# A change to a kernel

A Trainium2 kernel in raw Bass. Each change is traced through the code before it is run; then its result is given, and at the end why.

## The kernel

This version passes the check below. Parts that the changes do not touch are left out, as marked.

~~~python
import concourse.bass as bass
from concourse import mybir
from contextlib import ExitStack
def cond_resid_kernel(nc, x, subject, language, tau, wn2, bn2, blend, zx, zy, zr, l0_w, l0_b,
                      l1_w1, l1_b1, l1_w2, l1_b2, l1_gamma, l1_beta, tau_ctx, wg, bg, wn1, bn1,
                      wsoma, bsoma, wtemp, btemp, wout, l2_gamma, l2_beta, out):
    f32, f32r, bf16, i32 = mybir.dt.float32, mybir.dt.float32r, mybir.dt.bfloat16, mybir.dt.int32
    ALU, ACT, AX = mybir.AluOpType, mybir.ActivationFunctionType, mybir.AxisListType
    P = 128
    NB, T, C = x.shape
    NS = l0_w.shape[0]
    NL, _, H1 = l1_w1.shape
    D = tau.shape[0]
    HN = wn1.shape[1]
    CC = C // P
    Q = 8
    NK = T // Q
    KG = P // D
    NG = NK // KG
    QUAD = 32
    EPS = 1e-5
    W_TILES = [(0,), (1, 7), (2, 6), (3, 5), (4,)]
    NW = len(W_TILES)
    assert T == P and D == QUAD and C == 512 and H1 == P and HN == P and NL <= QUAD and NS <= QUAD
    with ExitStack() as ctx:
        def sb(name, shape, dt=f32):
            return ctx.enter_context(nc.sbuf_tensor(name, shape, dt))
        def sem(name):
            return ctx.enter_context(nc.semaphore(name))
        wg_r = sb("wg_r", [P, 2, 2 * CC, C], f32r)
        wsoma_r = sb("wsoma_r", [P, 2, CC, C], f32r)
        wn1_r = sb("wn1_r", [P, 2, CC, HN], f32r)
# ... lines 33 to 39 stand in the diff
        PART_ROW = (0, 2 * QUAD, 3 * QUAD)
        TB = {}
        at = 0
        for name, width in (("b0", C), ("b2", C), ("bg", C), ("bsoma", C),
                            ("btemp", C), ("b1", H1), ("bn1", HN)):
            TB[name] = (at, width)
            at += width
        tables = sb("tables", [P, at], bf16)
# ... lines 48 to 51 left out
        ones = sb("ones", [P, P], bf16)
        subj_hot = sb("subj_hot", [P, NB], bf16)
# ... lines 54 to 57 left out
        neigh = sb("neigh", [P, P])
        decay = sb("decay", [P, NK, D])
        spread = sb("spread", [P, KG, Q])
        blend_n = sb("blend_n", [P, C])
        vj = sb("vj", [P, Q, C], f32r)
        ctx_decay = sb("ctx_decay", [P, CC, T])
        gamma2 = sb("gamma2", [P, C])
        beta2 = sb("beta2", [P, C])
        zt = sb("zt", [P, NB, 4])
        zb = sb("zb", [P, 2, 4])
        bn2_c = sb("bn2_c", [P, 1])
        lo_rows = sb("lo_rows", [P, 1])
        scal = sb("scal", [P, 3])
        ids_sb = sb("ids_sb", [1, 2, NB], i32)
# ... lines 72 to 81 stand in the diff
        work = sb("work", [P, n_work])
# ... lines 83 to 99 stand in the diff
        st_c, mv_c, rs_c = sm[:, 16:22], sm[:, 24:26], sm[:, 28:31]
        prep = [n_table]
        def scratch(width, dt=f32):
            v = work[:, prep[0]:prep[0] + width]
# ... lines 104 to 116 stand in the diff
        e_j_f, p_f, alpha_j, alpha_ctx = scratch(Q), scratch(1), scratch(Q), scratch(1)
# ... lines 118 to 129 stand in the diff
        bank = [ctx.enter_context(nc.psum_tensor(f"bank{i}", [P, C], f32)) for i in range(8)]
        B_XG, B_C, B_A1, B_MOD, B_WG, B_R0, B_A2, B_R1 = bank
        h1_ps, h1T_ps, mt_ps, mn_ps = (B_MOD[:, 0:HN], B_MOD[:, P:2 * P], B_MOD[:, 2 * P:3 * P],
# ... lines 133 to 136 left out
        raw_loaded = [sem(f"raw_loaded_{n}") for n in ("wg_x", "wg_ctx", "wsoma", "wtemp", "wout")]
        wn1_loaded = sem("wn1_loaded")
        hi_made = sem("hi_made")
        lo_made = sem("lo_made")
        lo_made_pool = sem("lo_made_pool")
# ... lines 142 to 162 left out
        vj_lo = sem("vj_lo")
# ... lines 164 to 166 left out
        S = {n: sem(n) for n in ("x_loaded", "w0_loaded", "w1_loaded", "w2_loaded", "gamma_loaded", "beta_loaded",
                                 "out_stored")}
        names = """subj_set lang_set zb_set mix_set
            xT_turned xT_ready l0_done x1_ready x1T_turned x1T_ready h_done h_ready hT_turned hT_ready
            l1_done y_ready st1_ready mv1_ready ve1_ready rs1_ready nm1_ready n1_ready
            ng1_ready xb_ready x2_ready x2T_turned ctx_ready x2hi_ready x2lo_ready ctxhi_ready ctxlo_ready
# ... lines 173 to 179 stand in the diff
        def transfers(b, par):
            return 8 * b + 16 - 8 * par
        def live(b):
            return not isinstance(b, int) or 0 <= b < NB
        def past(b, n):
            return not isinstance(b, int) or b >= n
        def first(i):
            return isinstance(i, int) and i == -2
        def steps(engine, step):
# ... lines 189 to 192 left out
                step(i + 1, 1)
            for i in (NB - 2, NB - 1):
# ... lines 195 to 201 stand in the diff
        ACC_AT = {j: n for n, j in enumerate(j for js in W_TILES for j in js if j)}
        block = ctx.enter_context(nc.Block())
        @block.sync
# ... lines 205 to 214 stand in the diff
                load_matrix(1)
                for dst, src in ((idr[:, 0], subject), (idr[:, 1], language), (zraw[:, 0], zx), (zraw[:, 1], zy), (zraw[:, 2], zr)):
                    sp.dma_start(dst, src.partition_broadcast(P)).then_inc(const2_loaded, 16)
                sp.dma_start(wn1_raw, wn1.rearrange("(a p) h -> p a h", p=P)).then_inc(wn1_loaded, 16)
                load_matrix(2)
# ... lines 220 to 231 stand in the diff
                    if past(b, 1):
                        sp.wait_ge(S["h_done"], b)
                    sp.dma_start(w1_t[:, :, :], l1_w1[bass.ds(l_id, 1)].rearrange("l (a p) h -> p (l a) h", p=P)).then_inc(S["w1_loaded"], 16)
                    if past(b, 1):
                        sp.wait_ge(S["l1_done"], b)
                    sp.dma_start(w2_t[:, :], l1_w2[bass.ds(l_id, 1)].rearrange("l h c -> (l h) c")).then_inc(S["w2_loaded"], 16)
                    if past(b, 1):
                        sp.wait_ge(S["ng1_ready"], b)
                    sp.dma_start(gamma_t[:, :], l1_gamma[bass.ds(l_id, 1)].rearrange("l c -> (l c)").partition_broadcast(P)).then_inc(S["gamma_loaded"], 16)
                    if past(b, 1):
                        sp.wait_ge(S["x2_ready"], b)
# ... lines 243 to 248 stand in the diff
                def step(i, par):
                    if live(i + 2):
# ... lines 251 to 253 left out
                steps(sp, step)
                store_row(NB - 1)
                sp.wait_ge(S["out_stored"], 16 * NB)
        @block.gpsimd
        def _(pool):
            g_ = nc.gpsimd
            g_.memset(ident[:, :], 0.0).then_inc(pool_done, 1)
# ... lines 261 to 279 left out
            for n, value in enumerate((-0.5, EPS, -1.0)):
                g_.memset(scal[:, n:n + 1], value).then_inc(pool_done, 1)
            g_.memset(neigh[:, :], 0.0).then_inc(pool_done, 1)
# ... lines 283 to 290 left out
            def late_constants():
                pool.wait_ge(raw_decay, 2)
                g_.affine_select(out=decay[:, :, :], in_=decay[:, :, :], compare_op=ALU.is_ge, fill=0.0, base=-1,
                                 pattern=[[Q, NK], [0, D]], channel_multiplier=-1).then_inc(pool_done, 1)
                g_.affine_select(out=spread[:, :, :], in_=spread[:, :, :], compare_op=ALU.is_ge, fill=0.0, base=0,
                                 pattern=[[-D, KG], [0, Q]], channel_multiplier=1).then_inc(pool_done, 1)
                pool.wait_ge(pool_done, N_POOL - 1)
                g_.affine_select(out=spread[:, :, :], in_=spread[:, :, :], compare_op=ALU.is_ge, fill=0.0, base=D - 1,
                                 pattern=[[D, KG], [0, Q]], channel_multiplier=-1).then_inc(pool_done, 1)
                pool.wait_ge(pool_done, N_POOL)
                pool.wait_ge(S["lang_set"], 1)
# ... lines 302 to 314 stand in the diff
                at_ = 0
                for j in W_TILES[w]:
                    n = NK * (Q - j)
                    dst = pj[:, 0].rearrange("p (a t) -> p a t", a=CC)[:, :, NK * j:T]
                    src = pj[:, 1 + w % 2, at_:at_ + CC * n].rearrange("p (a t) -> p a t", a=CC)
                    if ACC_AT[j] or past(B, 1):
                        pool.wait_ge(S["acc_ready"], (Q - 1) * B + ACC_AT[j])
                    g_.tensor_tensor(dst, dst, src, ALU.add).then_inc(S["acc_ready"], 1)
                    at_ += CC * n
            def rstd(par_mv, par_rs, n, b):
# ... lines 325 to 328 left out
                g_.tensor_tensor(par_rs[:, 2:3], par_mv[:, 0:1], scal[:, 2:3], ALU.mult).then_inc(S[f"ve{n}_ready"], 1)
                pool.wait_ge(S[f"ve{n}_ready"], b + 1)
                g_.tensor_tensor(par_rs[:, 1:2], par_rs[:, 0:1], scal[:, 0:1], ALU.pow).then_inc(S[f"rs{n}_ready"], 1)
                pool.wait_ge(S[f"rs{n}_ready"], b + 1)
                g_.tensor_tensor(par_rs[:, 2:3], par_rs[:, 2:3], par_rs[:, 1:2], ALU.mult).then_inc(S[f"nm{n}_ready"], 1)
            def step(i, par):
                A, B, Cr = i + 2, i + 1, i
                if live(A):
                    if past(A, 1):
                        pool.wait_ge(S["l0_done"], A)
                    g_.tensor_copy(subj_rows[:, :], subj_hot[:, bass.ds(A, 1)].to_broadcast([P, T])).then_inc(S["subj_set"], 1)
                    if past(A, 1):
                        pool.wait_ge(S["l1_done"], A)
# ... lines 342 to 347 stand in the diff
                        pool.wait_ge(S["x3_ready"], B - 1)
                    g_.tensor_tensor(x2b[:, 1 - par], x2, beta2[:, :], ALU.add).then_inc(S["x2b_ready"], 1)
                    pool.wait_ge(S["ctxhi_ready"], B + 1)
                    g_.tensor_tensor(ctxh[:, 1], ctxT, ctxh[:, 0].bitcast(f32), ALU.subtract).then_inc(S["ctxlo_ready"], 1)
                if live(Cr):
                    if past(Cr, 2):
                        pool.wait_ge(S["fin_ready"], Cr - 1)
                    g_.tensor_copy(zb[:, par], zt[:, bass.ds(Cr, 1), :].rearrange("p a z -> p (a z)")).then_inc(S["zb_set"], 1)
                    pool.wait_ge(S["zb_set"], Cr + 1)
                    if past(Cr, 1):
                        pool.wait_ge(S["lap_done"], Cr)
                    g_.tensor_tensor(mixt, neigh[:, :], zb[:, par, 1:2].to_broadcast([P, P]), ALU.mult).then_inc(S["mix_set"], 1)
                    g_.tensor_tensor(mixi, ident[:, :], zb[:, par, 0:1].to_broadcast([P, P]), ALU.mult).then_inc(S["mix_set"], 1)
                    pool.wait_ge(S["mix_set"], 3 * Cr + 2)
                    g_.tensor_tensor(mix, mixt, mixi, ALU.add).then_inc(S["mix_set"], 1)
                if live(B):
                    pool.wait_ge(S["ghi_ready"], B + 1)
                    g_.tensor_tensor(gh[:, 1], g, gh[:, 0].bitcast(f32), ALU.subtract).then_inc(S["glo_ready"], 1)
                    for w in range(1, NW - 1):
                        add_terms(B, w)
                if live(A):
                    pool.wait_ge(S["beta_loaded"], 16 * (A + 1))
                    pool.wait_ge(S["x1_ready"], A + 1)
                    g_.tensor_tensor(xb, xb, x1, ALU.add).then_inc(S["xb_ready"], 1)
# ... lines 372 to 375 left out
                if live(Cr):
                    pool.wait_ge(S["n2_ready"], Cr + 1)
                    g_.tensor_tensor(x3, x3, gamma2[:, :], ALU.mult).then_inc(S["ng2_ready"], 1)
                    pool.wait_ge(S["ng2_ready"], Cr + 1)
                    g_.tensor_tensor(x3, x3, x2b[:, par], ALU.add).then_inc(S["x3_ready"], 1)
# ... lines 381 to 386 stand in the diff
                    add_terms(B, NW - 1)
            steps(pool, step)
        @block.scalar
        def _(act):
            a_ = nc.scalar
# ... lines 392 to 398 left out
                    act.dma_start(work[0:src.shape[0], o:o + w], src).then_inc(rows_loaded, 16)
            def hi_parts(n):
# ... lines 401 to 407 stand in the diff
            a_.activation(wn1_r[:, 0], wn1_raw, ACT.Copy).then_inc(wn1_hi, 1)
            hi_parts(2)
            act.wait_ge(const_loaded, N_CONST * 16)
            a_.activation(wn2_t[:, :].rearrange("p (r d) -> p r d", r=KG), wn2_raw.unsqueeze(1).to_broadcast([P, KG, D]), ACT.Copy).then_inc(wn1_hi, 1)
            a_.activation(lnat2, lnat, ACT.Abs).then_inc(achain, 1)
            act.wait_ge(achain, 1)
            a_.activation(lnat2, lnat2, ACT.Exp, scale=-1.0).then_inc(achain, 1)
            act.wait_ge(achain, 2)
            a_.activation(lnat2, lnat2, ACT.Ln, bias=1.0).then_inc(achain, 1)
            hi_parts(3)
            act.wait_ge(blend_shift, 1)
            a_.activation(bl_t, bl_t, ACT.Exp).then_inc(blend_exp, 1)
            act.wait_ge(expo_ready, 1)
            a_.activation(decay[:, :, :], decay[:, :, :], ACT.Exp).then_inc(raw_decay, 1)
# ... lines 422 to 427 stand in the diff
                for j in range(Q):
                    act.wait_ge(vj_full, j + 1)
                    a_.activation(vj[:, j], vtmp[:, j % 2], ACT.Copy).then_inc(vj_hi, 1)
            def step(i, par):
                A, B, Cr = i + 2, i + 1, i
                if live(B):
                    act.wait_ge(S["ctx_ready"], B + 1)
# ... lines 435 to 440 stand in the diff
                        act.wait_ge(S["h1T_turned"], B)
                    a_.activation(h1, h1_ps, ACT.Gelu).then_inc(S["h1_ready"], 1)
                if live(Cr):
# ... lines 444 to 449 stand in the diff
                if live(B):
                    act.wait_ge(S["h1T_turned"], B + 1)
                    if past(B, 1):
                        act.wait_ge(S["mod_done"], B)
# ... lines 454 to 464 stand in the diff
                        act.wait_ge(S["m_ready"], B)
                    a_.activation(mt, mt_ps, ACT.Tanh, bias=bn2_c[:, :], scale=0.5).then_inc(S["mt_ready"], 1)
# ... lines 467 to 472 stand in the diff
                    act.wait_ge(S["sgT_turned"], Cr + 1)
                    if past(Cr, 1):
                        act.wait_ge(S["out_done"], Cr)
                    a_.activation(sgh[:, 0], B_C[:, :], ACT.Copy).then_inc(S["sgT_ready"], 1)
                if live(B):
                    act.wait_ge(S["gT_turned"], B + 1)
                    if past(B, 1):
                        act.wait_ge(S["p_ready"], NW * B)
                    a_.activation(gT.rearrange("p (a q k) -> p a q k", a=CC, q=Q),
                                  B_XG[:, :].rearrange("p (a k q) -> p a q k", a=CC, q=Q), ACT.Copy).then_inc(S["gT_ready"], 1)
                    act.wait_ge(S["amat_ready"], B + 1)
                    if past(B, 1):
                        act.wait_ge(S["state_done"], NG * B)
# ... lines 486 to 497 stand in the diff
                        act.wait_ge(S["hT_turned"], A)
                    a_.activation(h, B_A1[:, 0:H1], ACT.Relu).then_inc(S["h_ready"], 1)
                if live(A):
# ... lines 501 to 503 left out
                    a_.activation(hT, B_A1[:, H1:2 * H1], ACT.Copy).then_inc(S["hT_ready"], 1)
                if live(Cr):
# ... lines 506 to 512 stand in the diff
                    a_.activation(x3, B_C[:, :], ACT.Identity, scale=rs_c[:, 1:2], bias=rs_c[:, 2:3]).then_inc(S["n2_ready"], 1)
                if live(A):
                    act.wait_ge(S["nm1_ready"], A + 1)
                    if past(A, 1):
                        act.wait_ge(S["x2_ready"], A)
# ... lines 518 to 523 stand in the diff
                if live(A):
                    act.wait_ge(S["x2T_turned"], A + 1)
                    if past(A, 1):
                        act.wait_ge(S["soma_done"], A)
                    a_.activation(x2h[:, 0], B_XG[:, :], ACT.Copy).then_inc(S["x2hi_ready"], 1)
                if live(B):
                    act.wait_ge(S["spread_done"], NG * (B + 1))
                    if live(A):
                        act.wait_ge(S["h_done"], A + 1)
                    if past(B, 1):
                        act.wait_ge(S["tn_turned"], B)
# ... lines 535 to 542 stand in the diff
        def _(dve):
            v_ = nc.vector
            v_.memset(work[0:QUAD, 0:n_table], 0.0).then_inc(rows_zeroed, 1)
            done = [0]
            def link(ins):
                ins.then_inc(dchain, 1)
                done[0] += 1
                dve.wait_ge(dchain, done[0])
            def lo_parts(n):
# ... lines 552 to 558 stand in the diff
            link(v_.memset(tables[QUAD:2 * QUAD, :], 0.0))
            lo_parts(0)
            lo_parts(1)
            dve.wait_ge(rows_loaded, 7 * 16)
            for part in range(3):
                rows = slice(PART_ROW[part], PART_ROW[part] + QUAD)
                if part:
                    before = slice(PART_ROW[part - 1], PART_ROW[part - 1] + QUAD)
                    link(v_.tensor_tensor(work[rows, 0:n_table], work[before, 0:n_table], tables[before, :], ALU.subtract))
                link(v_.tensor_copy(tables[rows, :], work[rows, 0:n_table]))
            dve.wait_ge(wn1_hi, 1)
            link(v_.tensor_tensor(wn1_r[:, 1], wn1_raw, wn1_r[:, 0].bitcast(f32), ALU.subtract))
# ... lines 571 to 588 left out
            v_.tensor_tensor(bl_t, bl_ps, bl_m.unsqueeze(2).to_broadcast([P, CC, D]), ALU.subtract).then_inc(blend_shift, 1)
# ... lines 590 to 592 left out
            for r in range(KG):
                v_.tensor_tensor(bl_rep[:, :, r], bl_t, bl_m.unsqueeze(2).to_broadcast([P, CC, D]), ALU.mult).then_inc(blend_soft, 1)
# ... lines 595 to 600 left out
            link(v_.tensor_scalar(decay[:, :, :], e_decay, 0.0, None, ALU.max))
            link(v_.tensor_tensor(decay[:, :, :], decay[:, :, :],
                                  lnat[:, 0:D].unsqueeze(1).to_broadcast([P, NK, D]), ALU.mult))
# ... lines 604 to 606 left out
            dve.wait_ge(achain, 5)
            link(v_.tensor_scalar(ctx_decay[:, :, :], ctx_decay[:, :, :], alpha_ctx, None, ALU.mult))
# ... lines 609 to 621 stand in the diff
                v_.bn_stats(st, src).then_inc(S[f"st{n}_ready"], 1)
                dve.wait_ge(S[f"st{n}_ready"], b + 1)
# ... lines 624 to 632 left out
            def chunk_terms(B, w):
                dve.wait_ge(S["w_done"], NW * B + w + 1)
                if w == 0:
                    if past(B, 1):
                        dve.wait_ge(S["temp_ready"], B)
# ... lines 638 to 643 stand in the diff
                    n = NK * (Q - j)
                    cols = slice(at_, at_ + CC * n)
                    ins = v_.tensor_tensor(pj[:, slot, cols].rearrange("p (a t) -> p a t", a=CC),
                                           ring[(w + 1) % 2][:, cols].rearrange("p (a t) -> p a t", a=CC),
                                           gT.rearrange("p (a t) -> p a t", a=CC)[:, :, 0:n], ALU.mult)
                    at_ += CC * n
# ... lines 650 to 655 stand in the diff
                    if past(Cr, 1):
                        dve.wait_ge(S["gate_done"], Cr)
                    v_.tensor_tensor(tempT.rearrange("p (a k q) -> p a k q", a=CC, q=Q),
                                     B_C[:, :].rearrange("p (a k q) -> p a k q", a=CC, q=Q),
# ... lines 660 to 668 stand in the diff
                    dve.wait_ge(S["m_ready"], B + 1)
                    v_.tensor_scalar(msh[:, :], m, lo_rows[:, :], None, ALU.mult).then_inc(S["msh_ready"], 1)
                    dve.wait_ge(S["msh_ready"], B + 1)
                    v_.tensor_tensor(ms[:, :].rearrange("p (q k) -> p q k", q=Q), m.rearrange("p (k q) -> p q k", q=Q),
                                     msh[:, :].bitcast(f32).rearrange("p (k q) -> p q k", q=Q), ALU.subtract).then_inc(S["ms_ready"], 1)
                    dve.wait_ge(S["tg_ready"], B + 1)
                    v_.scalar_tensor_tensor(g, g, 1.0, x2, ALU.add, ALU.mult).then_inc(S["g_ready"], 1)
                if live(Cr):
                    dve.wait_ge(S["sgT_ready"], Cr + 1)
                    v_.tensor_tensor(sgh[:, 1], B_C[:, :], sgh[:, 0].bitcast(f32), ALU.subtract).then_inc(S["sgTlo_ready"], 1)
                if live(B):
# ... lines 680 to 682 left out
                    v_.tensor_tensor(amat.rearrange("p (k d) -> p k d", d=D), decay[:, :, :],
                                     mn_ps[:, 0:D].unsqueeze(1).to_broadcast([P, NK, D]), ALU.mult).then_inc(S["amat_ready"], 1)
                if live(B):
                    dve.wait_ge(S["gT_ready"], B + 1)
                    chunk_terms(B, 0)
                    dve.wait_ge(S["amathi_ready"], B + 1)
                    v_.tensor_tensor(amath[:, 1], amat, amath[:, 0].bitcast(f32), ALU.subtract).then_inc(S["amatlo_ready"], 1)
# ... lines 690 to 692 left out
                if live(A):
                    dve.wait_ge(S["l0_done"], A + 1)
# ... lines 695 to 697 left out
                    v_.tensor_tensor(x1, B_A2[:, :], x_sb, ALU.add).then_inc(S["x1_ready"], 1)
                if first(i):
                    late_constants(1)
                if live(B):
                    for w in range(2, NW - 1):
                        chunk_terms(B, w)
                if live(Cr):
                    dve.wait_ge(S["out_done"], Cr + 1)
                    stats(B_C[:, :], st_c, 2, Cr)
# ... lines 707 to 713 stand in the diff
                if live(A):
                    dve.wait_ge(S["y_ready"], A + 1)
                    stats(y, st_a, 1, A)
                if live(B):
                    chunk_terms(B, NW - 1)
# ... lines 719 to 723 left out
                if first(i):
                    dve.wait_ge(pool_done, N_POOL)
                    dve.wait_ge(vj_lo, Q)
                    dve.wait_ge(lo_made, CC * 4)
                    dve.wait_ge(lo_made_pool, CC)
                    dve.wait_ge(wn1_hi, 2)
                if live(A):
                    dve.wait_ge(S["n1_ready"], A + 1)
                    dve.wait_ge(S["gamma_loaded"], 16 * (A + 1))
                    v_.tensor_tensor(n1, n1, gamma_t[:, :], ALU.mult).then_inc(S["ng1_ready"], 1)
# ... lines 734 to 738 left out
                    v_.tensor_tensor(x2, n1, xb, ALU.add).then_inc(S["x2_ready"], 1)
# ... lines 740 to 742 left out
                if live(A):
                    dve.wait_ge(S["x2hi_ready"], A + 1)
                    v_.tensor_tensor(x2h[:, 1], B_XG[:, :], x2h[:, 0].bitcast(f32), ALU.subtract).then_inc(S["x2lo_ready"], 1)
# ... lines 746 to 751 stand in the diff
                    dve.wait_ge(S["lap_done"], Cr + 1)
                    dve.wait_ge(S["nb_ready"], Cr + 1)
                    dve.wait_ge(S["nbe_ready"], Cr + 1)
# ... lines 755 to 762 stand in the diff
        def _(pe):
            mm = nc.tensor.matmul
            def turn(dst, src, n=CC):
                for a in range(n):
                    ins = nc.tensor.transpose(dst[:, a * P:(a + 1) * P], src[:, a * P:(a + 1) * P], ident[:, :])
                return ins
            def whole(dst, lhs, rhs, blocks=range(CC), start=False):
                for a in blocks:
                    ins = mm(dst, lhs[:, a * P:(a + 1) * P], rhs[:, a], start=(start and a == 0), stop=(a == CC - 1))
                return ins
            def split_hi(dst, lhs, rhs, first=0, blocks=range(CC), start=False):
                for a in blocks:
                    for part in range(2):
                        ins = mm(dst, lhs[0][:, a * P:(a + 1) * P], rhs[:, part, first + a],
                                 start=(start and a + part == 0), stop=False)
                return ins
            def split_lo(dst, lhs, rhs, first=0, blocks=range(CC), stop=False):
                for a in blocks:
                    ins = mm(dst, lhs[1][:, a * P:(a + 1) * P], rhs[:, 0, first + a], start=False, stop=(stop and a == CC - 1))
                return ins
            def split(dst, lhs, rhs, first=0, blocks=range(CC), stop=False):
# ... lines 784 to 789 stand in the diff
            for a in range(CC):
                ins = nc.tensor.transpose(bank[2][:, a * D:(a + 1) * D], bl_raw[0:D, a * P:(a + 1) * P], ident[0:D, 0:D])
            ins.then_inc(blend_turned, 1)
            pe.wait_ge(blend_soft, KG)
            for a in range(CC):
                ins = nc.tensor.transpose(bank[3][:, a * P:(a + 1) * P], bl_rep[:, a].rearrange("p r d -> p (r d)"), ident[:, :])
            ins.then_inc(blend_back, 1)
            pe.wait_ge(tables_ready, 1)
            def chunk_weights(B, w):
# ... lines 799 to 802 left out
                if w >= 2:
                    pe.wait_ge(S["p_ready"], NW * B + w - 1)
# ... lines 805 to 807 left out
                for j in W_TILES[w]:
                    n = NK * (Q - j)
                    for a in range(CC):
                        ins = mm(ring[(1 + w) % 2][:, at_ + a * n:at_ + (a + 1) * n], vj[:, j, a * P:(a + 1) * P],
# ... lines 812 to 814 left out
            def state(B, s_):
# ... lines 816 to 821 left out
                for a_part, g_part in ((0, 0), (0, 1), (1, 0)):
                    ins = mm(state_bank[s_][:, :], amath[:, a_part, s_ * P:(s_ + 1) * P], gh[:, g_part],
                             start=(a_part + g_part == 0), stop=(a_part == 1))
                ins.then_inc(S["state_done"], 1)
            def soma_part(B, blocks):
                if blocks[0] == 0:
                    mm(B_MOD[:, :], ones[:, :], table("bsoma"), start=True, stop=False)
                ins = split(B_MOD[:, :], x2_parts, wsoma_r, blocks=blocks, stop=True)
                if blocks[-1] == CC - 1:
                    ins.then_inc(S["soma_done"], 1)
            def spread_states(B):
                pe.wait_ge(S["u_ready"], NG * (B + 1))
                for s_ in range(NG):
                    ins = mm(B_WG[s_ * QUAD:(s_ + 1) * QUAD, :], spread[:, :, :].rearrange("p k q -> p (k q)"), u[:, s_],
                             start=True, stop=True, tile_position=(0, s_ * QUAD))
                    ins.then_inc(S["spread_done"], 1)
            def step(i, par):
# ... lines 839 to 855 left out
                if live(Cr):
# ... lines 857 to 860 left out
                    split_lo(B_C[:, :], temp_parts, wtemp_r, stop=True).then_inc(S["gate_done"], 1)
                if live(B):
                    pe.wait_ge(S["h1_ready"], B + 1)
                    nc.tensor.transpose(h1T_ps, h1, ident[:, :]).then_inc(S["h1T_turned"], 1)
                if live(A):
# ... lines 866 to 868 left out
                    turn(B_A1, x_sb).then_inc(S["xT_turned"], 1)
                if live(B):
                    pe.wait_ge(S["ctxhi_ready"], B + 1)
                    pe.wait_ge(S["ctxlo_ready"], B + 1)
                    split(B_WG[:, :], ctx_parts, wg_r, CC, range(2))
                    pe.wait_ge(S["h1T_ready"], B + 1)
                    mm(mt_ps, wn2_t[:, :], h1T, start=True, stop=True).then_inc(S["mod_done"], 1)
                    split(B_WG[:, :], ctx_parts, wg_r, CC, range(2, CC), stop=True).then_inc(S["wg_done"], 1)
                if live(Cr):
                    pe.wait_ge(S["sg_ready"], Cr + 1)
                    turn(B_C, sg).then_inc(S["sgT_turned"], 1)
                if live(B):
# ... lines 881 to 899 stand in the diff
                        chunk_weights(B, a - 2)
                if live(Cr):
                    pe.wait_ge(S["sgTlo_ready"], Cr + 1)
                    split_hi(B_C[:, :], sg_parts, wout_r, blocks=(0, 1), start=True)
                if live(B):
                    chunk_weights(B, 2)
                if live(A):
                    pe.wait_ge(S["x1_ready"], A + 1)
                    turn(B_A1, x1).then_inc(S["x1T_turned"], 1)
                if live(Cr):
                    split_hi(B_C[:, :], sg_parts, wout_r, blocks=(2, 3))
                if live(B):
                    chunk_weights(B, 3)
                if live(A):
# ... lines 914 to 917 left out
                    whole(B_A1[:, 0:H1], actT, w1_t).then_inc(S["h_done"], 1)
# ... lines 919 to 977 left out
~~~

## The check

Each version is built for the chip and then run in the instruction-level simulator with its race detector on. The run must end, and the outputs must be finite and agree with the reference within bounds. A version can fail by a data race, a semaphore race, a deadlock, NaN or inf, wrong values, a read of memory that it has not written, or a refusal by the build. The simulator fills memory that was never written with NaN and refuses most reads of bytes that still belong to an earlier tile.

## Change 1, to the kernel above

~~~diff
--- before.py
+++ after.py
@@ -33,7 +33,8 @@
         wtemp_r = sb("wtemp_r", [P, 2, CC, C], f32r)
         wout_r = sb("wout_r", [P, 2, CC, C], f32r)
         wn2_t = sb("wn2_t", [P, P])
-        w0_t = sb("w0_t", [P, CC, C])
+        w0_land = sb("w0_land", [P, CC // 2, C])
+        w0_r = sb("w0_r", [P, 2, CC, C], f32r)
         w1_t = sb("w1_t", [P, CC, H1])
         w2_t = sb("w2_t", [P, C])
         gamma_t = sb("gamma_t", [P, C])
@@ -72,10 +73,10 @@
         n_work = 0
         plan = {}
         for name, width in (("actT", C), ("x1", C), ("h", H1), ("hT", H1), ("y", C),
-                            ("n1", C), ("xb", C), ("x2", C), ("ctxT", C), ("g", C), ("gT", C), ("h1", HN),
+                            ("xb", C), ("x2", C), ("h1", HN),
                             ("h1T", HN), ("mt", T), ("m", T), ("pj", 3 * C),
                             ("u", NG * C), ("tempT", C), ("soma", C),
-                            ("x3", C), ("x2b", 2 * C), ("sq", C), ("nb", C), ("fin", C),
+                            ("x3", C), ("x2b", 2 * C), ("nb", C),
                             ("mix", P), ("mixt", P), ("mixi", P), ("small", 64), ("x", C)):
             plan[name] = (n_work, width)
             n_work += width
@@ -83,17 +84,22 @@
         def buf(name):
             o, w = plan[name]
             return work[:, o:o + w]
-        x_sb, fin = buf("x"), buf("fin")
-        actT, x1, h, hT, y, n1, xb, x2 = (buf(n) for n in ("actT", "x1", "h", "hT", "y", "n1", "xb", "x2"))
-        ctxT, g, gT, h1, h1T, mt, m = (buf(n) for n in ("ctxT", "g", "gT", "h1", "h1T", "mt", "m"))
+        x_sb = buf("x")
+        actT, x1, h, hT, y, xb, x2 = (buf(n) for n in ("actT", "x1", "h", "hT", "y", "xb", "x2"))
+        n1 = y
+        h1, h1T, mt, m = (buf(n) for n in ("h1", "h1T", "mt", "m"))
         pj = buf("pj").rearrange("p (w c) -> p w c", w=3)
         u = buf("u").rearrange("p (a c) -> p a c", a=NG)
         tempT, soma, x3 = (buf(n) for n in ("tempT", "soma", "x3"))
         amat = u[:, NG - 1]
         tn = actT
         sg = tempT
+        gT = tempT
+        g = soma
+        ctxT = pj[:, 2]
         x2b = buf("x2b").rearrange("p (a c) -> p a c", a=2)
-        sq, nb = buf("sq"), buf("nb")
+        nb = buf("nb")
+        sq, fin = x3, nb
         mix, mixt, mixi = buf("mix"), buf("mixt"), buf("mixi")
         sm = buf("small")
         st_a, mv_a, rs_a = sm[:, 0:6], sm[:, 8:10], sm[:, 12:15]
@@ -104,13 +110,16 @@
             prep[0] += width
             assert prep[0] <= plan["small"][0]
             return v.bitcast(dt) if dt is not f32 else v
-        raw = scratch(3 * CC * C).rearrange("p (s a c) -> p s a c", s=3, a=CC)
+        raw = scratch(2 * CC * C).rearrange("p (s a c) -> p s a c", s=2, a=CC)
         lnat, lnat2 = scratch(D + 2), scratch(D + 2)
         zraw = scratch(3 * NB).rearrange("p (z b) -> p z b", z=3)
         idr = scratch(2 * NB, i32).rearrange("p (z b) -> p z b", z=2)
         idf = scratch(2 * NB).rearrange("p (z b) -> p z b", z=2)
-        wn1_raw, wn2_raw, bl_raw = scratch(CC * HN).rearrange("p (a h) -> p a h", a=CC), scratch(D), scratch(C)
-        e_decay = scratch(NK * D, i32).rearrange("p (k d) -> p k d", k=NK)
+        wn1_raw, wn2_raw = scratch(CC * HN).rearrange("p (a h) -> p a h", a=CC), scratch(D)
+        early = scratch(2 * C)
+        e_decay = early[:, 0:NK * D].bitcast(i32).rearrange("p (k d) -> p k d", k=NK)
+        bl_raw = early[:, C:2 * C]
+        vtmp = early.rearrange("p (s c) -> p s c", s=2)
         e_spread = scratch(Q * KG, i32).rearrange("p (k q) -> p k q", q=Q)
         e_spread_f = scratch(Q * KG).rearrange("p (k q) -> p k q", q=Q)
         e_j, e_p = scratch(Q, i32), scratch(1, i32)
@@ -118,12 +127,12 @@
         bl_m = scratch(CC)
         bl_t = scratch(CC * D).rearrange("p (a d) -> p a d", a=CC)
         bl_rep = scratch(CC * KG * D).rearrange("p (a r d) -> p a r d", a=CC, r=KG)
-        vtmp = scratch(2 * C).rearrange("p (s c) -> p s c", s=2)
         x2h = sb("x2h", [P, 2, C], f32r)
         ctxh = sb("ctxh", [P, 2, C], f32r)
         temph = sb("temph", [P, 2, C], f32r)
         sgh = ctxh
         gh = temph
+        xh = temph
         amath = sb("amath", [P, 2, C], f32r)
         ms = sb("ms", [P, T], f32r)
         msh = sb("msh", [P, T], f32r)
@@ -173,7 +182,7 @@
             h1_done h1_ready h1T_turned h1T_ready mod_done mt_ready m_ready msh_ready ms_ready mn_turned
             amat_ready wg_done tg_ready g_ready gT_turned gT_ready w_done p_ready acc_ready soma_done
             soma_ready state_done u_ready spread_done tn_ready tn_turned temp_ready x2b_ready gate_done gate_ready sg_ready
-            temphi_ready templo_ready sgTlo_ready ghi_ready glo_ready amathi_ready amatlo_ready
+            temphi_ready templo_ready sgTlo_ready ghi_ready glo_ready xTlo_ready w0hi_ready w0lo_ready amathi_ready amatlo_ready
             sgT_turned sgT_ready out_done st2_ready mv2_ready ve2_ready rs2_ready nm2_ready n2_ready
             ng2_ready x3_ready sq_ready nb_ready nbe_ready lap_done lap_ready fin_ready""".split()
         S.update({n: sem(n) for n in names})
@@ -195,7 +204,7 @@
                 step(i, i % 2)
         MATRICES = [(wg[0:C], wg_r[:, :, 0:CC], 1.0), (wg[C:2 * C], wg_r[:, :, CC:2 * CC], 1.0),
                     (wsoma, wsoma_r, 1.0), (wtemp, wtemp_r, 1.0), (wout, wout_r, 0.5)]
-        BY_POOL = 3
+        BY_POOL = 2
         N_CONST = 8
         N_CONST2 = 5
         N_POOL = 6 + 4 + 3
@@ -205,10 +214,13 @@
         def _(sp):
             with nc.allow_non_contiguous_dma(reason="small constant rows and columns"):
                 def load_matrix(n):
-                    if n >= 3:
-                        sp.wait_ge(hi_made, CC * (n - 2))
-                        sp.wait_ge(lo_made, CC * (n - 2))
-                    sp.dma_start(raw[:, n % 3], MATRICES[n][0].rearrange("(a p) c -> p a c", p=P)).then_inc(raw_loaded[n], 16)
+                    if n >= 2:
+                        sp.wait_ge(hi_made, CC * (n - 1))
+                        if n - 2 == BY_POOL:
+                            sp.wait_ge(lo_made_pool, CC)
+                        else:
+                            sp.wait_ge(lo_made, CC * (n - 1))
+                    sp.dma_start(raw[:, n % 2], MATRICES[n][0].rearrange("(a p) c -> p a c", p=P)).then_inc(raw_loaded[n], 16)
                 sp.dma_start(ids_sb[0:1, 0, :], subject.rearrange("(a b) -> a b", a=1)).then_inc(ids_loaded, 16)
                 sp.dma_start(ids_sb[0:1, 1, :], language.rearrange("(a b) -> a b", a=1)).then_inc(ids_loaded, 16)
                 load_matrix(0)
@@ -220,12 +232,16 @@
                 load_matrix(3)
                 load_matrix(4)
                 sp.wait_ge(ids_loaded, 2 * 16)
+                def load_w0(b, half, s_id):
+                    if half or past(b, 1):
+                        sp.wait_ge(S["w0hi_ready"], 2 * b + half)
+                        sp.wait_ge(S["w0lo_ready"], 2 * b + half)
+                    blocks = slice(half * P * CC // 2, (half + 1) * P * CC // 2)
+                    sp.dma_start(w0_land[:, :, :], l0_w[bass.ds(s_id, 1), blocks].rearrange("s (a p) c -> p (s a) c", p=P)).then_inc(S["w0_loaded"], 16)
                 def load_row(b):
                     s_id = sp.value_load(ids_sb[0:1, 0, bass.ds(b, 1)], min_val=0, max_val=NS - 1)
                     l_id = sp.value_load(ids_sb[0:1, 1, bass.ds(b, 1)], min_val=0, max_val=NL - 1)
-                    if past(b, 1):
-                        sp.wait_ge(S["l0_done"], b)
-                    sp.dma_start(w0_t[:, :, :], l0_w[bass.ds(s_id, 1)].rearrange("s (a p) c -> p (s a) c", p=P)).then_inc(S["w0_loaded"], 16)
+                    load_w0(b, 0, s_id)
                     if past(b, 1):
                         sp.wait_ge(S["x1_ready"], b)
                     sp.dma_start(x_sb, x[bass.ds(b, 1)].rearrange("a t c -> (a t) c")).then_inc(S["x_loaded"], 16)
@@ -243,6 +259,7 @@
                     elif isinstance(b, int) and b == 0:
                         sp.wait_ge(tables_ready, 1)
                     sp.dma_start(xb, l1_beta[bass.ds(l_id, 1)].rearrange("l c -> (l c)").partition_broadcast(P)).then_inc(S["beta_loaded"], 16)
+                    load_w0(b, 1, s_id)
                 def store_row(b):
                     sp.wait_ge(S["fin_ready"], b + 1)
                     sp.dma_start(out[bass.ds(b, 1)].rearrange("a t c -> (a t) c"), fin).then_inc(S["out_stored"], 16)
@@ -302,13 +319,12 @@
                 for j in range(Q):
                     pool.wait_ge(vj_hi, j + 1)
                     g_.tensor_tensor(vj[P // 2:P, j], vtmp[P // 2:P, j % 2], vj[P // 2:P, j].bitcast(f32), ALU.subtract).then_inc(vj_lo, 1)
-                pool.wait_ge(vj_lo, Q)
-                for a in range(CC):
-                    parts = MATRICES[BY_POOL][1]
-                    pool.wait_ge(hi_made, CC * BY_POOL + a + 1)
-                    g_.tensor_tensor(parts[:, 1, a], raw[:, BY_POOL % 3, a], parts[:, 0, a].bitcast(f32), ALU.subtract).then_inc(lo_made_pool, 1)
             pool.wait_ge(pool_done, n_done)
             assert n_done == N_POOL - 3
+            for a in range(CC):
+                parts = MATRICES[BY_POOL][1]
+                pool.wait_ge(hi_made, CC * BY_POOL + a + 1)
+                g_.tensor_tensor(parts[:, 1, a], raw[:, BY_POOL % 2, a], parts[:, 0, a].bitcast(f32), ALU.subtract).then_inc(lo_made_pool, 1)
             pool.wait_ge(tables_ready, 1)
             def add_terms(B, w):
                 pool.wait_ge(S["p_ready"], NW * B + w + 1)
@@ -342,6 +358,7 @@
                     g_.tensor_copy(lang_rows[:, :], lang_hot[:, bass.ds(A, 1)].to_broadcast([P, T])).then_inc(S["lang_set"], 1)
                 if first(i):
                     late_constants()
+                    pool.wait_ge(vj_lo, Q)
                 if live(B):
                     pool.wait_ge(S["x2_ready"], B + 1)
                     if past(B, 2):
@@ -381,6 +398,7 @@
                     pool.wait_ge(S["x3_ready"], Cr + 1)
                     if past(Cr, 1):
                         pool.wait_ge(S["lap_ready"], Cr)
+                        pool.wait_ge(S["out_stored"], 16 * Cr)
                     g_.tensor_tensor(nb[:, 1:C - 1], x3[:, 0:C - 2], x3[:, 2:C], ALU.add).then_inc(S["nb_ready"], 1)
                     g_.tensor_tensor(nb[:, 0:C:C - 1], x3[:, 1:C - 1:C - 3], x3[:, 1:C - 1:C - 3], ALU.add).then_inc(S["nbe_ready"], 1)
                 if live(B):
@@ -401,7 +419,7 @@
                 act.wait_ge(raw_loaded[n], 16)
                 _, parts, factor = MATRICES[n]
                 for a in range(CC):
-                    a_.activation(parts[:, 0, a], raw[:, n % 3, a], ACT.Copy, scale=factor).then_inc(hi_made, 1)
+                    a_.activation(parts[:, 0, a], raw[:, n % 2, a], ACT.Copy, scale=factor).then_inc(hi_made, 1)
             hi_parts(0)
             hi_parts(1)
             act.wait_ge(wn1_loaded, 16)
@@ -422,6 +440,11 @@
             a_.activation(spread[:, :, :], e_spread_f, ACT.Exp, scale=lnat[:, D:D + 1]).then_inc(raw_decay, 1)
             a_.activation(alpha_j, e_j_f, ACT.Exp, scale=lnat[:, D:D + 1]).then_inc(achain, 1)
             a_.activation(alpha_ctx, lnat[:, D + 1:D + 2], ACT.Exp).then_inc(achain, 1)
+            def w0_hi(b, half):
+                act.wait_ge(S["w0_loaded"], 32 * b + 16 * half + 16)
+                if past(b, 1):
+                    act.wait_ge(S["l0_done"], b)
+                a_.activation(w0_r[:, 0, half * CC // 2:(half + 1) * CC // 2], w0_land[:, :, :], ACT.Copy).then_inc(S["w0hi_ready"], 1)
             act.wait_ge(tables_ready, 1)
             def late_constants():
                 hi_parts(4)
@@ -435,6 +458,8 @@
                     if past(B, 1):
                         act.wait_ge(S["wg_done"], B)
                     a_.activation(ctxh[:, 0], ctxT, ACT.Copy).then_inc(S["ctxhi_ready"], 1)
+                if live(A):
+                    w0_hi(A, 0)
                 if live(B):
                     act.wait_ge(S["h1_done"], B + 1)
                     if past(B, 1):
@@ -444,6 +469,7 @@
                     act.wait_ge(S["temp_ready"], Cr + 1)
                     act.wait_ge(S["state_done"], NG * (Cr + 1))
                     a_.activation(temph[:, 0], tempT, ACT.Copy).then_inc(S["temphi_ready"], 1)
+                if live(Cr):
                     act.wait_ge(S["gate_done"], Cr + 1)
                     act.wait_ge(S["templo_ready"], Cr + 1)
                     a_.activation(sg, B_C[:, :], ACT.Tanh, scale=0.5).then_inc(S["gate_ready"], 1)
@@ -454,11 +480,10 @@
                     a_.activation(h1T, h1T_ps, ACT.Copy).then_inc(S["h1T_ready"], 1)
                 if live(A):
                     act.wait_ge(S["xT_turned"], A + 1)
-                    if past(A, 1):
-                        act.wait_ge(S["h_done"], A)
-                    if past(A, 2):
-                        act.wait_ge(S["tn_turned"], A - 1)
-                    a_.activation(actT, B_A1[:, :], ACT.Copy).then_inc(S["xT_ready"], 1)
+                    if live(Cr):
+                        act.wait_ge(S["gate_done"], Cr + 1)
+                    a_.activation(xh[:, 0], B_A1[:, :], ACT.Copy).then_inc(S["xT_ready"], 1)
+                    w0_hi(A, 1)
                 if live(B):
                     act.wait_ge(S["mod_done"], B + 1)
                     if past(B, 1):
@@ -467,6 +492,8 @@
                     act.wait_ge(S["wg_done"], B + 1)
                     if past(B, 1):
                         act.wait_ge(S["glo_ready"], B)
+                    if live(Cr):
+                        act.wait_ge(S["sg_ready"], Cr + 1)
                         act.wait_ge(S["gT_turned"], B)
                     a_.activation(g, B_WG[:, :], ACT.Tanh, scale=0.5).then_inc(S["tg_ready"], 1)
                 if live(Cr):
@@ -486,12 +513,15 @@
                         act.wait_ge(S["gate_done"], B)
                     a_.activation(amath[:, 0], amat, ACT.Copy).then_inc(S["amathi_ready"], 1)
                     act.wait_ge(S["g_ready"], B + 1)
+                    if live(A):
+                        act.wait_ge(S["l0_done"], A + 1)
                     a_.activation(gh[:, 0], g, ACT.Copy).then_inc(S["ghi_ready"], 1)
                 if first(i):
                     late_constants()
                 if live(A):
                     act.wait_ge(S["x1T_turned"], A + 1)
-                    act.wait_ge(S["l0_done"], A + 1)
+                    if live(Cr):
+                        act.wait_ge(S["tn_turned"], Cr + 1)
                     a_.activation(actT, B_A1[:, :], ACT.Copy).then_inc(S["x1T_ready"], 1)
                     act.wait_ge(S["h_done"], A + 1)
                     if past(A, 1):
@@ -506,7 +536,7 @@
                     act.wait_ge(S["nm2_ready"], Cr + 1)
                     act.wait_ge(S["out_done"], Cr + 1)
                     if past(Cr, 1):
-                        act.wait_ge(S["sq_ready"], Cr)
+                        act.wait_ge(S["fin_ready"], Cr)
                         act.wait_ge(S["nbe_ready"], Cr)
                         act.wait_ge(S["nb_ready"], Cr)
                         act.wait_ge(S["lap_done"], Cr)
@@ -518,6 +548,7 @@
                     a_.activation(n1, y, ACT.Identity, scale=rs_a[:, 1:2], bias=rs_a[:, 2:3]).then_inc(S["n1_ready"], 1)
                 if live(B):
                     act.wait_ge(S["soma_done"], B + 1)
+                    act.wait_ge(S["glo_ready"], B + 1)
                     if past(B, 1):
                         act.wait_ge(S["sg_ready"], B)
                     a_.activation(soma, B_MOD[:, :], ACT.Gelu).then_inc(S["soma_ready"], 1)
@@ -535,8 +566,9 @@
                     a_.activation(tn, B_WG[:, :], ACT.Copy).then_inc(S["tn_ready"], 1)
                 if live(Cr):
                     act.wait_ge(S["x3_ready"], Cr + 1)
-                    if past(Cr, 1):
-                        act.wait_ge(S["fin_ready"], Cr)
+                    act.wait_ge(S["lap_done"], Cr + 1)
+                    act.wait_ge(S["nb_ready"], Cr + 1)
+                    act.wait_ge(S["nbe_ready"], Cr + 1)
                     a_.activation(sq, x3, ACT.Square).then_inc(S["sq_ready"], 1)
             steps(act, step)
         @block.vector
@@ -552,7 +584,7 @@
                 _, parts, factor = MATRICES[n]
                 for a in range(CC):
                     dve.wait_ge(hi_made, CC * n + a + 1)
-                    v_.scalar_tensor_tensor(parts[:, 1, a], raw[:, n % 3, a], factor, parts[:, 0, a].bitcast(f32),
+                    v_.scalar_tensor_tensor(parts[:, 1, a], raw[:, n % 2, a], factor, parts[:, 0, a].bitcast(f32),
                                             ALU.mult, ALU.subtract).then_inc(lo_made, 1)
             for r in range(KG):
                 link(v_.memset(lo_rows[r * D:(r + 1) * D, :], float(r % 2)))
@@ -609,13 +641,17 @@
             dve.wait_ge(blend_copied, 1)
             v_.memset(ctx_decay[:, :, 0:1], 0.0).then_inc(tables_ready, 1)
             dve.wait_ge(tables_ready, 1)
+            def w0_lo(b, half):
+                dve.wait_ge(S["w0hi_ready"], 2 * b + half + 1)
+                blocks = slice(half * CC // 2, (half + 1) * CC // 2)
+                v_.tensor_tensor(w0_r[:, 1, blocks], w0_land[:, :, :], w0_r[:, 0, blocks].bitcast(f32), ALU.subtract).then_inc(S["w0lo_ready"], 1)
             def late_constants(half):
                 for j in ((0, 1, 2, 3, 4, 5), (6, 7))[half]:
                     if j >= 2:
                         dve.wait_ge(vj_lo, j - 1)
                     v_.tensor_scalar(vtmp[:, j % 2], blend_n[:, :], alpha_j[:, j:j + 1], None, ALU.mult).then_inc(vj_full, 1)
                     if j == 1:
-                        lo_parts(2)
+                        lo_parts(3)
                 if half:
                     lo_parts(4)
             def stats(src, st, n, b):
@@ -638,6 +674,8 @@
                 elif w > 2 or past(B, 1):
                     before = sum(len(js) for js in W_TILES[1:w - 1]) if w > 2 else sum(len(js) for js in W_TILES[1:NW - 2 + w]) - (Q - 1)
                     dve.wait_ge(S["acc_ready"], (Q - 1) * B + before)
+                if w == 1:
+                    dve.wait_ge(S["ctxlo_ready"], B + 1)
                 slot = 0 if w == 0 else 1 + w % 2
                 at_ = 0
                 for j in W_TILES[w]:
@@ -650,6 +688,8 @@
                 ins.then_inc(S["p_ready"], 1)
             def step(i, par):
                 A, B, Cr = i + 2, i + 1, i
+                if live(A):
+                    w0_lo(A, 0)
                 if live(Cr):
                     dve.wait_ge(S["tn_turned"], Cr + 1)
                     dve.wait_ge(S["acc_ready"], (Q - 1) * (Cr + 1))
@@ -660,9 +700,14 @@
                                      pj[:, 0].rearrange("p (a q k) -> p a k q", a=CC, q=Q), ALU.add).then_inc(S["temp_ready"], 1)
                     dve.wait_ge(S["temphi_ready"], Cr + 1)
                     v_.tensor_tensor(temph[:, 1], tempT, temph[:, 0].bitcast(f32), ALU.subtract).then_inc(S["templo_ready"], 1)
+                if live(Cr):
                     dve.wait_ge(S["gate_ready"], Cr + 1)
                     dve.wait_ge(S["soma_ready"], Cr + 1)
                     v_.scalar_tensor_tensor(sg, sg, 1.0, soma, ALU.add, ALU.mult).then_inc(S["sg_ready"], 1)
+                if live(A):
+                    dve.wait_ge(S["xT_ready"], A + 1)
+                    v_.tensor_tensor(xh[:, 1], B_A1[:, :], xh[:, 0].bitcast(f32), ALU.subtract).then_inc(S["xTlo_ready"], 1)
+                    w0_lo(A, 1)
                 if live(B):
                     dve.wait_ge(S["mt_ready"], B + 1)
                     v_.tensor_scalar(m, mt, 0.25, 0.5, ALU.mult, ALU.add).then_inc(S["m_ready"], 1)
@@ -707,7 +752,7 @@
                 if live(A):
                     dve.wait_ge(S["l1_done"], A + 1)
                     if past(A, 1):
-                        dve.wait_ge(S["n1_ready"], A)
+                        dve.wait_ge(S["x2_ready"], A)
                     v_.tensor_tensor(y, B_A2[:, :], x1, ALU.add).then_inc(S["y_ready"], 1)
                 if live(Cr):
                     aggregate(st_c, mv_c, 2)
@@ -746,6 +791,7 @@
                     if past(A, 1):
                         dve.wait_ge(S["ctxlo_ready"], A)
                         dve.wait_ge(S["ctxhi_ready"], A)
+                        dve.wait_ge(S["acc_ready"], (Q - 1) * (A - 1) + sum(len(js) for js in W_TILES[1:NW - 1]))
                     v_.tensor_tensor_scan(ctxT, ctx_decay[:, :, :].rearrange("p a t -> p (a t)"), B_XG[:, :], 0.0,
                                           ALU.mult, ALU.add).then_inc(S["ctx_ready"], 1)
                 if live(Cr):
@@ -755,8 +801,6 @@
                     v_.scalar_tensor_tensor(nb, nb, zb[:, par, 2:3], B_C[:, :], ALU.mult, ALU.add).then_inc(S["lap_ready"], 1)
                     dve.wait_ge(S["lap_ready"], Cr + 1)
                     dve.wait_ge(S["sq_ready"], Cr + 1)
-                    if past(Cr, 1):
-                        dve.wait_ge(S["out_stored"], 16 * Cr)
                     v_.scalar_tensor_tensor(fin, sq, zb[:, par, 3:4], nb, ALU.mult, ALU.add).then_inc(S["fin_ready"], 1)
             steps(dve, step)
         @block.tensor
@@ -784,6 +828,7 @@
                 split_hi(dst, lhs, rhs, first, blocks)
                 return split_lo(dst, lhs, rhs, first, blocks, stop)
             sg_parts, temp_parts = (sgh[:, 0], sgh[:, 1]), (temph[:, 0], temph[:, 1])
+            x_parts = xh[:, 0], xh[:, 1]
             x2_parts, ctx_parts = (x2h[:, 0], x2h[:, 1]), (ctxh[:, 0], ctxh[:, 1])
             pe.wait_ge(ident_ready, 1)
             pe.wait_ge(const_loaded, N_CONST * 16)
@@ -881,19 +926,21 @@
                     pe.wait_ge(S["m_ready"], B + 1)
                     nc.tensor.transpose(mn_ps, m, ident[:, :]).then_inc(S["mn_turned"], 1)
                 if live(A):
-                    pe.wait_ge(S["xT_ready"], A + 1)
-                    pe.wait_ge(S["w0_loaded"], 16 * (A + 1))
+                    pe.wait_ge(S["xTlo_ready"], A + 1)
+                    pe.wait_ge(S["w0lo_ready"], 2 * A + 1)
                     pe.wait_ge(S["subj_set"], A + 1)
                     if past(A, 1):
                         pe.wait_ge(S["y_ready"], A)
                     mm(B_A2[:, :], subj_rows[:, :], table("b0"), start=True, stop=False)
-                    whole(B_A2[:, :], actT, w0_t, (0,))
+                    split(B_A2[:, :], x_parts, w0_r, blocks=(0,))
                 if live(B):
                     pe.wait_ge(S["g_ready"], B + 1)
                     turn(B_XG, g).then_inc(S["gT_turned"], 1)
                 for a in range(1, CC):
                     if live(A):
-                        ins = whole(B_A2[:, :], actT, w0_t, (a,))
+                        if a == CC // 2:
+                            pe.wait_ge(S["w0lo_ready"], 2 * A + 2)
+                        ins = split(B_A2[:, :], x_parts, w0_r, blocks=(a,), stop=True)
                         if a == CC - 1:
                             ins.then_inc(S["l0_done"], 1)
                     if live(B) and a > 1:
~~~

### Trace

1. Hunks in order.
- `w0_t` (8 KiB per partition) becomes `w0_land` [P,2,C] plus `w0_r` [P,2,4,C].
- The plan drops n1, ctxT, g, gT, sq and fin, and adds aliases: `n1 = y`, `gT = tempT`, `g = soma`, `ctxT = pj[:, 2]`, `sq, fin = x3, nb`.
- Scratch: `raw` goes from three slots to two; `early` holds e_decay, bl_raw and vtmp. `xh = temph`.
- Three semaphores are added. `BY_POOL` goes from 3 to 2.
- SP: new gates in `load_matrix`; `load_w0` loads in halves, with half 1 last in `load_row`.
- Pool: the BY_POOL lo parts move before `tables_ready`; a `vj_lo` wait and an `out_stored` wait are added.
- ACT: `w0_hi`, xT into xh, changed guards on g, gh, actT, x3, soma and sq.
- DVE: `w0_lo`, xTlo, `lo_parts(3)`, guards on pj, y, ctxT and fin.
- PE: layer 0 becomes `split` over hi and lo.

2. Space. Added: 4 + 16 - 8 = 12 KiB. Removed: six 512-word fp32 buffers = 12 KiB. Net growth is zero, so the allocation does not grow.

3. New layout in words. n_table = 2816. actT 0, x1 512, h 1024, hT 1152, y 1280, xb 1792, x2 2304, h1 2816, h1T, mt, m up to 3328, pj 3328-4864 (ctxT 4352-4864), u 4864-6912, tempT 6912-7424, soma 7424-7936, x3 7936-8448, x2b 8448-9472, nb 9472-9984, mixes to 10368, then small and x. Scratch: raw[0] 2816-4864, raw[1] 4864-6912, early at 7524+7NB, end at 9283+7NB. The assert against 10368 holds for NB up to 155; the value of NB is not printed.

4. Does the two-slot matrix pipeline deadlock or overwrite?
- Load 2 needs hi 4 and lo 4, both from matrix 0.
- Load 3 needs hi 8 and lo 8, from DVE `lo_parts(0)` and `lo_parts(1)`.
- Load 4 has `n - 2 == BY_POOL`, so it needs hi 12 and lo_made_pool 4.
- Pool makes those four at hi 9..12, before `tables_ready`, and ACT makes hi 9..12 in its preamble.
- `lo_parts(3)` brings lo_made to 12 and `lo_parts(4)` to 16; DVE's `lo_made, CC * 4` is 16.

wsoma has factor 1.0, so Pool's plain subtraction is right. Every wait has a producer that comes earlier.

5. Does a step buffer land on scratch still in use? In trip i=-2 only A=0 lives. Its work buffers lie below 2816, except ctxT, which is inside raw[0]. The scan into it follows DVE's waits for `vj_lo, Q`, lo_made 16 and lo_made_pool 4 in the same trip, so matrix 4 has been read. `lo_parts` waits on hi_made, which covers ACT's reads.

In trip -1, ACT's first write waits for `ctx_ready`, which is behind that scan, so h1, mt, g and gT follow it. Pool's x2b overlaps vtmp and alpha_j; it waits for `x2_ready`, which is behind the same DVE waits, and for its own `vj_lo, Q`.

6. Does `early` clash internally? e_decay (16*32 = 512 words) is read by a linked DVE op before `tables_ready`. bl_raw is read by PE before DVE takes `bl_ps`. vtmp is first written by DVE later still. Both readers are finished.

7. w0 halves, row 0: `load_w0(0,0)` is free and raises w0_loaded to 16, which `w0_hi(0,0)` awaits. Half 1 waits for hi 1 and lo 1, then gives 32. Row 1 half 0 waits for 2 and 2; a middle row b waits for 2b. Only one of these DMAs is ever in flight, so each multiple of 16 means landed data, which meets the Trainium skill's DMA rule about a shared semaphore. The slice `[1, 256, 512]` rearranges to [128, 2, 512], matching `w0_land`. Old `w0_r` data is protected by ACT's `l0_done, b`; DVE inherits it through w0hi.

8. Can half 1 stall the step? SP first waits for x1, h, l1, ng1 and x2 of row b-1, all from the previous trip. ACT `w0_hi(A,0)` needs ctx_ready from the previous trip. DVE `w0_lo(A,0)` opens its step. ACT `w0_hi(A,1)` then holds mt, and DVE `w0_lo(A,1)` holds m, but neither SP nor the earlier work needs those. PE asks for `w0lo_ready, 2 * A + 2` only at a=2. No cycle appears.

9. temph shared by temp, xh and gh. temph(Cr) waits for `state_done` of Cr, hence gh was read. xh(A) waits for `gate_done, Cr + 1`. gh(B) waits for `l0_done, A + 1`. In trip -1 there is no Cr; xh row 1 follows `l0_done, 1` from `w0_hi(1,0)`. In the last trips without A, ACT has already passed gate_done. The lo parts follow their hi signals. The bank B_A1 is read by ACT, then by DVE after `xT_ready`; PE rewrites it after `x1_ready`, which needs l0 and hence xTlo. No bank meeting arises.

10. Does waiting for l0_done before gh close a cycle? PE's l0 passes `chunk_weights(B, 0)` on the way, whose head is left out; its printed waits before w=2 show no gh. The g turn needs g_ready, from ACT and DVE work before gh. Pool's glo comes after. It drains.

11. tempT: temp, sg, gT. sg waits for gate_done and templo. gT is written after ACT's own `sgT_turned, Cr + 1` and `p_ready, NW * B`. DVE's next tempT write follows `acc_ready, 7 * (Cr + 1)`, so the products that read gT are finished.

12. soma and g. g waits for `sg_ready, Cr + 1`, so the old soma was read. `gT_turned` now sits under `live(Cr)`, which is exactly B>=1 here. soma waits for `glo_ready, B + 1`, which implies ghi; ACT passed `gT_turned, B + 1` earlier. All three readers of g are covered.

13. ctxT in pj[:, 2]. Slots are w=1 to 2, w=2 to 1, w=3 to 2, w=4 to 1. Before w=1 DVE waits for `ctxlo_ready, B + 1`, which implies ctxhi. The next scan waits for acc 7(A-1) + 6; tiles 1..3 give exactly six adds, so w=3 has been consumed. The last add is on slot 1.

14. y/n1: ACT rewrites y after nm1, behind the statistics; the next y waits for `x2_ready, A`. actT: x1T waits for `tn_turned, Cr + 1`; the removed l0_done wait is implied by x1T_turned, and layer 0 no longer reads actT.

15. x3/sq and nb/fin. The in-place square waits for lap_done, nb_ready and nbe_ready; the next x3 waits for `fin_ready, Cr`. Pool's nb waits for `out_stored, 16 * Cr`. The SP lines placing store_row in a step are left out; the trailing `store_row(NB - 1)` fits row i-1 stored in step i. `load_row` needs nothing from that step's nb, so no loop shows.

16. Operands: xTlo has one PSUM and one SBUF input. w0_lo's two SBUF inputs start at partition 0, so the Trainium skill's VectorE quadrant hang does not apply. The `split` takes f32r on both sides; the bias matmul carries `start=True`, and only a=3 stops. The three products are hi·hi, hi·lo and lo·hi, which keep about the former precision.

17. Weighing. No fault was found in the printed lines. The riskiest new access is xh in temph, which three users share, closed by `act.wait_ge(S["l0_done"], A + 1)` before gh and `gate_done, Cr + 1` before xh. Residual risk is in unseen lines, mainly a wait order on PE or SP. The forecast is a pass.

Verdict before the run: it passes the check (chance of passing: 83 in 100).

### Result

The version passed the check.

## Why change 1 passed

A near version deadlocked:

~~~text
DeadlockException: Deadlock detected!
simulate(): machine quiescent with 13 timeline(s) still parked — deadlock:
  The program has branches, so an instruction said to be still to come may never run.
  Core 0: ACT is stuck at I-1443 (EventSemaphore, just before kernel.py:447): w0_loaded (Sem136) is 1024 and must be >= 1040. Everything found on this core that adds to it has run; SP I-404 (DMACopy, kernel.py:240) is the last in program order.
[cut]
~~~

From that version to this one (the hunks that bear on the fault; 10 others are left out):

~~~diff
--- before.py
+++ after.py
@@ -460,4 +459,6 @@
                         act.wait_ge(S["wg_done"], B)
                     a_.activation(ctxh[:, 0], ctxT, ACT.Copy).then_inc(S["ctxhi_ready"], 1)
+                if live(A):
+                    w0_hi(A, 0)
                 if live(B):
                     act.wait_ge(S["h1_done"], B + 1)
@@ -524,6 +524,4 @@
                         act.wait_ge(S["tn_turned"], Cr + 1)
                     a_.activation(actT, B_A1[:, :], ACT.Copy).then_inc(S["x1T_ready"], 1)
-                    if live(A + 1):
-                        w0_hi(A + 1, 0)
                     act.wait_ge(S["h_done"], A + 1)
                     if past(A, 1):
@@ -692,4 +689,6 @@
             def step(i, par):
                 A, B, Cr = i + 2, i + 1, i
+                if live(A):
+                    w0_lo(A, 0)
                 if live(Cr):
                     dve.wait_ge(S["tn_turned"], Cr + 1)
@@ -749,6 +747,4 @@
                     for w in range(2, NW - 1):
                         chunk_terms(B, w)
-                if live(A + 1):
-                    w0_lo(A + 1, 0)
                 if live(Cr):
                     dve.wait_ge(S["out_done"], Cr + 1)
~~~

The easiest place to break is the lookahead of the new w0 conversion at the last row. `live` returns true for any index that is not a Python int, so inside the rolled loop it bounds nothing; only the loop range does.

The near version asked, under `if live(A + 1):`, for `w0_hi(A + 1, 0)`, and DVE likewise for `w0_lo(A + 1, 0)`. `w0_hi` waits for `32 * b + 16 * half + 16`. The message's 1040 is b = 32, half 0. The 1024 reached is 64 loads of 16, or 32 rows, and the message finds every adder run. So NB is likely 32: ACT waited for a row past the end, most likely in the last rolled trip (A = 31), since in the printed trips `for i in (NB - 2, NB - 1)` the ints make `live` false.

In the passing version `if live(A):` guards `w0_hi(A, 0)` and `w0_lo(A, 0)` with the same A whose x row is converted in that step. The highest request is then row NB - 1, half 1: 32 * 31 + 32 = 1024, which the loads reach. The rule comes from the code of `live` and the wait formula; the message supplies the numbers. The loop range itself is left out. The pass says nothing further about the chip.

The trace in hindsight. The pass rests chiefly on steps 7 and 8, which count the w0 waits and find no cycle. They ran row 0, row 1 and a middle row but not the last, and never tested `live` on a loop index, where the near version hung.

Step 5 is false in "Its work buffers lie below 2816, except ctxT": row A also uses small at 10368 to 10432 and x at 10432 to 10944. Both lie beyond the scratch limit of 10368, so its conclusion stands.

Step 10 rested on the left-out head of `chunk_weights`, step 15 on the left-out placing of `store_row`; the result settles both for this run.

To carry over. When a conversion step is given a one-row lookahead in a rolled loop, check its guard on the last rolled trip: a helper that is true for every non-int index does not stop a wait for row NB, which is never loaded.
